# A change to a kernel

A Trainium2 kernel in Tile for eight cores. Each change is traced through the code before it is run; then its result is given, and at the end why.

## The reference

~~~python
import numpy as np
import jax
import jax.numpy as jnp
def _softmax(x, axis=-1):
    return jax.nn.softmax(x, axis=axis)
def _gelu(x):
    return jax.nn.gelu(x, approximate=True)
def _silu(x):
    return jax.nn.silu(x)
def _sigmoid(x):
    return jax.nn.sigmoid(x)
def _layernorm(x, axis=-1, eps=1e-05):
    m = jnp.mean(x, axis=axis, keepdims=True)
    v = jnp.var(x, axis=axis, keepdims=True)
    return (x - m) / jnp.sqrt(v + eps)
def _scatter_add(tgt, idx, src, axis=0):
    return tgt.at[idx].add(src)
def _segment_sum(src, seg, n):
    return jax.ops.segment_sum(src, seg, n)
kernel_name = 'mk_seq_postln_d1_jaxref_r4_9938ad'
def setup_float32(seed: int=0):
    np.random.seed(seed)
    _w = jnp.asarray
    def _L0_attn_setup():
        import jax, jax.numpy as jnp
        import numpy as np
        DIM = 256
        HEADS = 16
        HEAD_DIM = DIM // HEADS
        SCALE = float(HEAD_DIM ** (-0.25))
        ROPE_BASE = 10000.0
        def apply_rope(x):
            B, N, H, D = x.shape
            half = D // 2
            inv_freq = 1.0 / ROPE_BASE ** (jnp.arange(half, dtype=jnp.float32) / half)
            freqs = jnp.arange(N, dtype=jnp.float32)[:, None] * inv_freq[None, :]
            cos = jnp.cos(freqs)[None, :, None, :].astype(x.dtype)
            sin = jnp.sin(freqs)[None, :, None, :].astype(x.dtype)
            x1, x2 = (x[..., :half], x[..., half:])
            return jnp.concatenate([x1 * cos - x2 * sin, x1 * sin + x2 * cos], axis=-1)
        key = jax.random.key(0)
        k1, k2, k3 = jax.random.split(key, 3)
        x = jax.random.normal(k1, (4, 1024, DIM), dtype=jnp.float32)
        w_qkv = jax.random.normal(k2, (DIM, 3 * DIM), dtype=jnp.float32) * 0.02
        w_out = jax.random.normal(k3, (DIM, DIM), dtype=jnp.float32) * 0.02
        return {'x': x, 'w_qkv': w_qkv, 'w_out': w_out}
    _L0_attn_in = _L0_attn_setup()
    def _L0_ffn_setup():
        import jax, jax.numpy as jnp
        import numpy as np
        TOP_K = 32
        TEMPERATURE = 1.0
        PARAM_SCALE = 0.02
        def _compose_weight(logits, A, B):
            vals, idx = jax.lax.top_k(logits, TOP_K)
            w = jax.nn.softmax(vals / TEMPERATURE)
            A_sel = A[idx]
            B_sel = B[idx]
            return jnp.einsum('k,kir,kro->io', w, A_sel, B_sel)
        key = jax.random.key(0)
        ks = jax.random.split(key, 7)
        B, S, D, F, P, R = (2, 256, 256, 1024, 64, 64)
        x = jax.random.normal(ks[0], (B, S, D), dtype=jnp.float32)
        fc1_A = jax.random.normal(ks[1], (P, D, R), dtype=jnp.float32) * PARAM_SCALE
        fc1_B = jax.random.normal(ks[2], (P, R, F), dtype=jnp.float32) * PARAM_SCALE
        fc2_A = jax.random.normal(ks[3], (P, F, R), dtype=jnp.float32) * PARAM_SCALE
        fc2_B = jax.random.normal(ks[4], (P, R, D), dtype=jnp.float32) * PARAM_SCALE
        fc1_logits = jax.random.normal(ks[5], (P,), dtype=jnp.float32)
        fc2_logits = jax.random.normal(ks[6], (P,), dtype=jnp.float32)
        return {'x': x, 'fc1_A': fc1_A, 'fc1_B': fc1_B, 'fc2_A': fc2_A, 'fc2_B': fc2_B, 'fc1_logits': fc1_logits, 'fc2_logits': fc2_logits}
    _L0_ffn_in = _L0_ffn_setup()
    _d = {'L0_attn_x': _L0_attn_in['x'], 'L0_attn_w_qkv': _L0_attn_in['w_qkv'], 'L0_attn_w_out': _L0_attn_in['w_out'], 'L0_ffn_fc1_A': _L0_ffn_in['fc1_A'], 'L0_ffn_fc1_B': _L0_ffn_in['fc1_B'], 'L0_ffn_fc2_A': _L0_ffn_in['fc2_A'], 'L0_ffn_fc2_B': _L0_ffn_in['fc2_B'], 'L0_ffn_fc1_logits': _L0_ffn_in['fc1_logits'], 'L0_ffn_fc2_logits': _L0_ffn_in['fc2_logits']}
    _x0 = _d['L0_attn_x']
    _d['L0_attn_x'] = jax.random.normal(jax.random.fold_in(jax.random.key(0), 1), (8, 1024, 256), dtype=_x0.dtype)
    del _x0
    return _d
def reference_float32(L0_attn_x, L0_attn_w_qkv, L0_attn_w_out, L0_ffn_fc1_A, L0_ffn_fc1_B, L0_ffn_fc2_A, L0_ffn_fc2_B, L0_ffn_fc1_logits, L0_ffn_fc2_logits):
    def _L0_attn_ref(x, w_qkv, w_out):
        import jax, jax.numpy as jnp
        import numpy as np
        DIM = 256
        HEADS = 16
        HEAD_DIM = DIM // HEADS
        SCALE = float(HEAD_DIM ** (-0.25))
        ROPE_BASE = 10000.0
        def apply_rope(x):
            B, N, H, D = x.shape
            half = D // 2
            inv_freq = 1.0 / ROPE_BASE ** (jnp.arange(half, dtype=jnp.float32) / half)
            freqs = jnp.arange(N, dtype=jnp.float32)[:, None] * inv_freq[None, :]
            cos = jnp.cos(freqs)[None, :, None, :].astype(x.dtype)
            sin = jnp.sin(freqs)[None, :, None, :].astype(x.dtype)
            x1, x2 = (x[..., :half], x[..., half:])
            return jnp.concatenate([x1 * cos - x2 * sin, x1 * sin + x2 * cos], axis=-1)
        B, N, D = x.shape
        qkv = x @ w_qkv
        q, k, v = jnp.split(qkv, 3, axis=-1)
        q = q.reshape(B, N, HEADS, HEAD_DIM)
        k = k.reshape(B, N, HEADS, HEAD_DIM)
        v = v.reshape(B, N, HEADS, HEAD_DIM)
        q = apply_rope(q)
        k = apply_rope(k)
        q = jax.nn.elu(q * SCALE) + 1.0
        k = jax.nn.elu(k * SCALE) + 1.0
        qT = jnp.moveaxis(q, 1, 0)
        kT = jnp.moveaxis(k, 1, 0)
        vT = jnp.moveaxis(v, 1, 0)
        kv0 = jnp.zeros((B, HEADS, HEAD_DIM, HEAD_DIM), dtype=q.dtype)
        ks0 = jnp.zeros((B, HEADS, HEAD_DIM), dtype=q.dtype)
        def step(carry, qkv_t):
            kv, ks = carry
            qt, kt, vt = qkv_t
            kv = kv + jnp.einsum('bhd,bhm->bhdm', kt, vt)
            ks = ks + kt
            denom = jnp.maximum(jnp.einsum('bhd,bhd->bh', qt, ks), 1e-06)
            out_t = jnp.einsum('bhd,bhdm->bhm', qt, kv) / denom[..., None]
            return ((kv, ks), out_t)
        _, outT = jax.lax.scan(step, (kv0, ks0), (qT, kT, vT))
        out = jnp.moveaxis(outT, 0, 1).reshape(B, N, D)
        return out @ w_out
    def _L0_ffn_ref(x, fc1_A, fc1_B, fc2_A, fc2_B, fc1_logits, fc2_logits):
        import jax, jax.numpy as jnp
        import numpy as np
        TOP_K = 32
        TEMPERATURE = 1.0
        PARAM_SCALE = 0.02
        def _compose_weight(logits, A, B):
            vals, idx = jax.lax.top_k(logits, TOP_K)
            w = jax.nn.softmax(vals / TEMPERATURE)
            A_sel = A[idx]
            B_sel = B[idx]
            return jnp.einsum('k,kir,kro->io', w, A_sel, B_sel)
        W1 = _compose_weight(fc1_logits, fc1_A, fc1_B)
        W2 = _compose_weight(fc2_logits, fc2_A, fc2_B)
        h = jax.nn.gelu(jnp.einsum('bsd,df->bsf', x, W1))
        return jnp.einsum('bsf,fd->bsd', h, W2)
    x = L0_attn_x
    x = _layernorm(x + _L0_attn_ref(x, L0_attn_w_qkv, L0_attn_w_out), axis=-1)
    x = _layernorm(x + _L0_ffn_ref(x, L0_ffn_fc1_A, L0_ffn_fc1_B, L0_ffn_fc2_A, L0_ffn_fc2_B, L0_ffn_fc1_logits, L0_ffn_fc2_logits), axis=-1)
    return x
_drawn_inputs = setup_float32
def setup_float32(seed=0):
    import zlib
    import numpy as np
    out = dict(_drawn_inputs(seed))
    spreads = {}
    factors = {'L0_attn_w_qkv': 6.397,
     'L0_attn_w_out': 6.432,
     'L0_ffn_fc1_A': 8.0,
     'L0_ffn_fc1_B': 8.0,
     'L0_ffn_fc2_A': 8.0,
     'L0_ffn_fc2_B': 8.0,
     'L0_ffn_fc1_logits': 8.0,
     'L0_ffn_fc2_logits': 8.0}
    for name, (base, spread) in spreads.items():
        noise = np.random.default_rng([zlib.crc32(name.encode()), seed]).standard_normal(out[name].shape)
        drawn = base * np.exp(spread * noise) if base else spread * noise
        out[name] = jnp.asarray(drawn.astype(out[name].dtype))
    for name, factor in factors.items():
        out[name] = (out[name] * factor).astype(out[name].dtype)
    return out
def setup_inputs():
    return {k: jnp.asarray(v).astype(jnp.bfloat16) for k, v in setup_float32(0).items()}
def reference(**inputs):
    out = reference_float32(**{k: v.astype(jnp.float32) for k, v in inputs.items()})
    return jax.tree.map(lambda v: v.astype(jnp.bfloat16), out)
~~~

## The kernel

This version passes the check below.

~~~python
import contextlib
import numpy as np
import ml_dtypes
import concourse.bass as bass
from concourse import mybir
from concourse.libnrt import PhysicalAddress, get_dma_mask_from_physical, logical_to_physical_core_id
F32 = mybir.dt.float32
BF = mybir.dt.bfloat16
U32 = mybir.dt.uint32
ALU = mybir.AluOpType
ACTF = mybir.ActivationFunctionType
AX = mybir.AxisListType
P = 128
NT = 8
D = 256
H = 16
HD = 16
FF = 1024
NR = 8
ALL = ("core_a", "core_b", "hbm")
def input_shard_spec():
    return {
        "L0_attn_x": (ALL, None, None),
        "L0_ffn_fc1_A": (None, "core_a", None),
        "L0_ffn_fc1_B": (None, None, ("core_b", "hbm")),
        "L0_ffn_fc2_A": (None, ALL, None),
    }
C_ID, C_COS, C_SIN = 0, 128, 256
C_SPLIT = 384
C_CAUSAL, C_BLK, C_IOTA, C_LT, C_RQ, C_I = 384, 512, 648, 776, 840, 841
C_END = 842
def _tables():
    scale = float(HD ** (-0.25))
    half = HD // 2
    inv = (1.0 / np.float32(10000.0) ** (np.arange(half, dtype=np.float32) / np.float32(half))).astype(np.float32)
    fr = np.arange(NT * P, dtype=np.float32)[:, None] * inv[None, :]
    cos = np.cos(fr).astype(np.float32) * scale
    sin = np.sin(fr).astype(np.float32) * scale
    bt = np.zeros((P, C_END), np.float32)
    for t in range(NT):
        c, s = cos[t * P:(t + 1) * P], sin[t * P:(t + 1) * P]
        bt[:, C_COS + t * 16:C_COS + t * 16 + 16] = np.concatenate([c, c], 1)
        bt[:, C_SIN + t * 16:C_SIN + t * 16 + 16] = np.concatenate([-s, s], 1)
    bt[:, C_ID:C_ID + P] = np.eye(P)
    j, i = np.meshgrid(np.arange(P), np.arange(P), indexing="ij")
    bt[:, C_CAUSAL:C_CAUSAL + P] = (i >= j)
    for h in range(8):
        bt[h * 16:(h + 1) * 16, C_BLK + h * 17:C_BLK + (h + 1) * 17] = 1.0
    ii = np.arange(P)
    bt[:, C_IOTA:C_IOTA + P] = (ii % 32)[None, :]
    bt[:, C_LT:C_LT + 64] = (np.arange(64)[None, :] < ii[:, None])
    bt[:, C_RQ] = ii // 32
    bt[:, C_I] = ii
    return bt.astype(ml_dtypes.bfloat16)
def send(nc, cc, arm, sem, every, mine, out, t0, n):
    lg = arm.logical
    r = lg % NR
    phys = [logical_to_physical_core_id(lg - r + k, arm.node_id_4, trn_type="TRN2") for k in range(NR)]
    masks = [get_dma_mask_from_physical(p, phys[0]) for p in phys]
    dst = PhysicalAddress.from_phys(phys[0])
    cols = slice(t0 * D, (t0 + n) * D)
    if r:
        cc.remote_dma(every[:, r - 1, cols], mine[:, t0:t0 + n, :].rearrange("p t d -> p (t d)"), remote_sem=sem,
                      pid=dst.pnc, routing_id=dst.rid, dma_engine_mask=masks[r])
    else:
        cc.wait_entry_barrier(synchronizes=[])
        cc.wait_inc(sem, sum(m.bit_count() for m in masks[1:]), acquire=[every[:, :, cols]])
        for t in range(t0, t0 + n):
            nc.sync.dma_start(out=out[1:NR, t * P:(t + 1) * P, :].rearrange("r p d -> p r d"),
                              in_=every[:, :, t * D:(t + 1) * D])
def kernel(tc, ins, outs):
    nc = tc.nc
    x_d, wqkv_d, wout_d = ins["L0_attn_x"], ins["L0_attn_w_qkv"], ins["L0_attn_w_out"]
    a1_d, b1_d = ins["L0_ffn_fc1_A"], ins["L0_ffn_fc1_B"]
    a2_d, b2_d = ins["L0_ffn_fc2_A"], ins["L0_ffn_fc2_B"]
    lg = [ins["L0_ffn_fc1_logits"], ins["L0_ffn_fc2_logits"]]
    out = outs[0]
    bt_d = nc.inline_tensor(_tables(), name="ktab_bf")
    ENG = mybir.EngineType
    CH = [list(range(NR))]
    with (
        tc.sbuf_pool(name="pers", bufs=1) as pp,
        tc.sbuf_pool(name="work", bufs=3) as wp,
        tc.psum_pool(name="ps", bufs=1) as ps,
        contextlib.ExitStack() as es,
    ):
        es.enter_context(tc.manual_schedule(engines={ENG.PE, ENG.Activation, ENG.DVE, ENG.Pool}))
        def S(shape, dt=F32, name="s_ps"):
            return ps.tile(shape, dt, name=name, tag="S", bufs=4)
        def Y(shape, dt=F32, name="y_ps"):
            return ps.tile(shape, dt, name=name, tag="Y", bufs=2)
        def O(shape, dt=F32, name="o_ps"):
            return ps.tile(shape, dt, name=name, tag="O", bufs=1)
        lrow = pp.tile([64, 2, 64], BF, name="lrow")
        cst = pp.tile([P, 3], F32, name="cst")
        ones = pp.tile([64, P], F32, name="ones")
        bt = pp.tile([P, C_END], BF, name="bt")
        x_sb = pp.tile([P, NT, D], BF, name="x_sb")
        wqkv = pp.tile([P, 2, 768], BF, name="wqkv")
        wout = pp.tile([P, 2, D], BF, name="wout")
        xv = x_d[0].rearrange("(t p) d -> p t d", p=P)
        nc.sync.dma_start(out=x_sb[:, 0:2], in_=xv[:, 0:2])
        nc.scalar.dma_start(out=bt[:, 0:C_SPLIT], in_=bt_d[:, 0:C_SPLIT])
        nc.sync.dma_start(out=wqkv[:], in_=wqkv_d.rearrange("(a p) n -> p a n", p=P))
        for s, eng in enumerate((nc.scalar, nc.sync)):
            eng.dma_start(out=lrow[:, s, :], in_=lg[s].rearrange("(o k) -> o k", o=1).to_broadcast([64, 64]))
        nc.scalar.dma_start(out=bt[:, C_SPLIT:C_END], in_=bt_d[:, C_SPLIT:C_END])
        nc.sync.dma_start(out=x_sb[:, 2:4], in_=xv[:, 2:4])
        nc.sync.dma_start(out=x_sb[:, 4:8], in_=xv[:, 4:8])
        nc.sync.dma_start(out=wout[:], in_=wout_d.rearrange("(a p) n -> p a n", p=P))
        ident = bt[:, C_ID:C_ID + P]
        causal = bt[:, C_CAUSAL:C_CAUSAL + P]
        every = pp.tile([P, NR - 1, NT * D], BF, name="every")
        vaug = pp.tile([P, NT, H, 17], BF, name="vaug")
        qx = [pp.tile([P, 2, D], BF, name=f"qx{i}") for i in range(3)]
        nc.gpsimd.memset(cst[:, 2:3], -0.5)
        nc.gpsimd.memset(ones[:], 1.0)
        nc.gpsimd.memset(vaug[:, :, :, 16:17], 1.0)
        for q in qx:
            nc.gpsimd.memset(q[:], 0.0)
        xT = pp.tile([P, 2, NT, P], BF, name="xT")
        qT = pp.tile([P, 2, 2, NT, P], BF, name="qT")
        kT = pp.tile([P, 2, NT, P], BF, name="kT")
        ktok = pp.tile([P, NT, D], BF, name="ktok")
        def xtr(t, tag, eng):
            xt_ps = tag([P, 2, P], BF, name="xt_ps")
            for a in range(2):
                nc.tensor.transpose(xt_ps[:, a, :], x_sb[:, t, a * P:(a + 1) * P], ident)
            eng(out=xT[:, :, t, :], in_=xt_ps[:])
        lcol = pp.tile([64, 2], F32, name="lcol")
        nmax = pp.tile([64, 2], F32, name="nmax")
        gt = pp.tile([64, 2], F32, name="gt")
        eq = pp.tile([64, 2], F32, name="eq")
        rank = pp.tile([64, 2], F32, name="rank")
        ee = pp.tile([64, 2, 2], F32, name="ee")
        esel = pp.tile([64, 2], F32, name="esel")
        junk = pp.tile([64, 6, 64], F32, name="junk")
        perm = pp.tile([64, 2, P], F32, name="perm")
        widx = []
        def topk_a():
            nc.vector.tensor_copy(out=cst[:, 0:2], in_=bt[:, C_RQ:C_RQ + 2])
            for s in range(2):
                nc.vector.scalar_tensor_tensor(out=junk[:, s], in0=lrow[:, s, :], scalar=1.0, in1=ident[0:64, 0:64],
                                               op0=ALU.mult, op1=ALU.mult, accum_out=lcol[:, s:s + 1])
            nc.vector.tensor_reduce(out=nmax[:], in_=lrow[:], axis=AX.X, op=ALU.max, negate=True)
            for s in range(2):
                nc.scalar.activation(out=ee[:, s, 1:2], in_=lcol[:, s:s + 1], func=ACTF.Exp, bias=nmax[:, s:s + 1])
                nc.vector.tensor_copy(out=ee[:, s, 0:1], in_=cst[0:64, 1:2])
                nc.vector.tensor_scalar(out=junk[:, 4 + s], in0=lrow[:, s, :], scalar1=lcol[:, s:s + 1], scalar2=None,
                                        op0=ALU.is_gt, op1=ALU.add, accum_out=gt[:, s:s + 1])
                nc.vector.scalar_tensor_tensor(out=junk[:, 2 + s], in0=lrow[:, s, :], scalar=lcol[:, s:s + 1],
                                               in1=bt[0:64, C_LT:C_LT + 64], op0=ALU.is_equal, op1=ALU.mult,
                                               accum_out=eq[:, s:s + 1])
            nc.vector.tensor_tensor(out=rank[:], in0=gt[:], in1=eq[:], op=ALU.add)
            for s in range(2):
                nc.vector.tensor_scalar(out=perm[:, s, :], in0=bt[0:64, C_IOTA:C_IOTA + P], scalar1=rank[:, s:s + 1],
                                        scalar2=None, op0=ALU.is_equal)
                nc.vector.scalar_tensor_tensor(out=esel[:, s:s + 1], in0=rank[:, s:s + 1], scalar=31.5,
                                               in1=ee[:, s, 1:2], op0=ALU.is_lt, op1=ALU.mult)
        def topk_b():
            pi = O([P, 2, 4], name="pi")
            for s in range(2):
                nc.tensor.matmul(pi[:, s, 0:2], lhsT=perm[:, s, :], rhs=ee[:, s, :], start=True, stop=True)
            for s in range(2):
                nc.tensor.matmul(pi[:, s, 2:3], lhsT=ones[:], rhs=esel[:, s:s + 1], start=True,
                                 stop=True)
            for s in range(2):
                idxa = pp.tile([32, 1], U32, name=f"idxa{s}")
                idxb = pp.tile([P, 1], U32, name=f"idxb{s}")
                rs = pp.tile([P, 1], F32, name=f"rs{s}")
                w = pp.tile([P, 1], F32, name=f"w{s}")
                nc.vector.tensor_copy(out=idxa[:], in_=pi[0:32, s, 0:1])
                nc.vector.tensor_scalar(out=idxb[:], in0=pi[:, s, 0:1], scalar1=4.0, scalar2=cst[:, 0:1],
                                        op0=ALU.mult, op1=ALU.add)
                nc.vector.reciprocal(out=rs[:], in_=pi[:, s, 2:3])
                nc.vector.tensor_tensor(out=w[:], in0=pi[:, s, 1:2], in1=rs[:], op=ALU.mult)
                widx.append((idxa, idxb, w))
        abig, bbig = [], []
        RUN = 8192 - 48
        def gathers():
            for s, (ad, bd) in enumerate(((a1_d, b1_d), (a2_d, b2_d))):
                idxa, idxb, w = widx[s]
                ab = pp.tile([P, 8192], BF, name=f"ab{s}")
                bb = pp.tile([P, 16, 256], BF, name=f"bb{s}")
                for rq in range(4):
                    nc.gpsimd.indirect_dma_start(
                        out=ab[32 * rq:32 * rq + 32, 0:RUN], out_offset=None,
                        in_=ad.rearrange("k d r -> k (d r)"),
                        in_offset=bass.IndirectOffsetOnAxis(ap=idxa[:, 0:1], axis=0),
                        element_offset=rq * 16)
                nc.gpsimd.indirect_dma_start(
                    out=bb[:].rearrange("p a b -> p (a b)"), out_offset=None,
                    in_=bd.rearrange("k (q r) f -> (k q) (r f)", q=4),
                    in_offset=bass.IndirectOffsetOnAxis(ap=idxb[:, 0:1], axis=0))
                abig.append(ab)
                bbig.append(bb)
        tmp = {}
        def qkv(t):
            qk_ps = S([P, 512], name="qk_ps")
            v_ps = Y([P, 256], name="v_ps")
            for a in range(2):
                nc.tensor.matmul(qk_ps[:], lhsT=xT[:, a, t, :], rhs=wqkv[:, a, 0:512], start=(a == 0), stop=(a == 1))
            for a in range(2):
                nc.tensor.matmul(v_ps[:], lhsT=xT[:, a, t, :], rhs=wqkv[:, a, 512:768], start=(a == 0), stop=(a == 1))
            tmp["qkv", t] = (qk_ps, v_ps)
        def evac(t):
            qk_ps, v_ps = tmp.pop(("qkv", t))
            qk = wp.tile([P, 512], BF, name="qk")
            nc.scalar.copy(out=qk[:], in_=qk_ps[:])
            nc.scalar.copy(out=vaug[:, t, :, 0:16], in_=v_ps[:].rearrange("p (h e) -> p h e", h=H))
            tmp["qk", t] = qk
        def rope(t, pool_add):
            qk = tmp.pop(("qk", t))
            ta = wp.tile([P, 512], BF, name="ta")
            tb = wp.tile([P, 512], BF, name="tb")
            cosv = bt[:, C_COS + t * 16:C_COS + t * 16 + 16].unsqueeze(1).to_broadcast([P, 32, 16])
            nc.vector.tensor_tensor(out=ta[:].rearrange("p (h e) -> p h e", e=16),
                                    in0=qk[:].rearrange("p (h e) -> p h e", e=16), in1=cosv, op=ALU.mult)
            qk4 = qk[:].rearrange("p (h u e) -> p h u e", u=2, e=8)
            tb4 = tb[:].rearrange("p (h u e) -> p h u e", u=2, e=8)
            for u in range(2):
                sv = bt[:, C_SIN + t * 16 + u * 8:C_SIN + t * 16 + u * 8 + 8].unsqueeze(1).to_broadcast([P, 32, 8])
                nc.vector.tensor_tensor(out=tb4[:, :, u, :], in0=qk4[:, :, 1 - u, :], in1=sv, op=ALU.mult)
            tt = wp.tile([P, 512], BF, name="tt")
            (nc.gpsimd if pool_add else nc.vector).tensor_tensor(out=tt[:], in0=ta[:], in1=tb[:], op=ALU.add)
            tmp["tt", t] = tt
        def expo(t):
            tt = tmp["tt", t]
            te = wp.tile([P, 512], BF, name="te")
            nc.scalar.activation(out=te[:], in_=tt[:], func=ACTF.Exp)
            tmp["te", t] = te
        def elu(t):
            tt, te = tmp.pop(("tt", t)), tmp.pop(("te", t))
            t1 = wp.tile([P, 512], BF, name="t1")
            nc.vector.tensor_scalar(out=t1[:], in0=tt[:], scalar1=1.0, scalar2=None, op0=ALU.add)
            tu = wp.tile([P, 512], BF, name="tu")
            nc.vector.tensor_scalar(out=tu[:], in0=te[:], scalar1=1.0, scalar2=None, op0=ALU.min)
            q = qx[t % 3]
            for o in range(2):
                def ev(ap):
                    return ap.rearrange("p (g o e) -> p g o e", o=2, e=16)[:, :, o, :]
                nc.vector.tensor_tensor(out=ev(q[:, o, :]), in0=ev(t1[:, 0:256]), in1=ev(tu[:, 0:256]), op=ALU.max)
            nc.vector.tensor_tensor(out=ktok[:, t, :], in0=t1[:, 256:512], in1=tu[:, 256:512], op=ALU.max)
        def qktr(t):
            q = qx[t % 3]
            tr = S([P, 6, P], BF, name="tr_ps")
            for a in range(2):
                for o in range(2):
                    nc.tensor.transpose(tr[:, a * 2 + o, :], q[:, o, a * P:(a + 1) * P], ident)
                nc.tensor.transpose(tr[:, 4 + a, :], ktok[:, t, a * P:(a + 1) * P], ident)
            tmp["tr", t] = tr
        def trevac(t):
            tr = tmp.pop(("tr", t))
            nc.vector.tensor_copy(out=qT[:, :, :, t, :].rearrange("p a o k -> p (a o) k"), in_=tr[:, 0:4, :])
            nc.scalar.copy(out=kT[:, :, t, :], in_=tr[:, 4:6, :])
        def ok(t):
            return 0 <= t < NT
        def a1_period(t):
            if ok(t + 4):
                xtr(t + 4, O, nc.scalar.copy)
            if ok(t + 2):
                qkv(t + 2)
            if ok(t + 1):
                evac(t + 1)
            if ok(t):
                rope(t, t >= 4)
                expo(t)
            if ok(t - 1):
                elu(t - 1)
                qktr(t - 1)
            if ok(t - 2):
                trevac(t - 2)
        x1 = pp.tile([P, NT, D], BF, name="x1")
        eps_nh = cst[:, 2:3]
        def ln_stats(key, src_ps):
            st6 = wp.tile([P, 6], F32, name="st6")
            mv = wp.tile([P, 2], F32, name="mv")
            nc.vector.bn_stats(out=st6[:], in_=src_ps)
            nc.vector.bn_aggr(out=mv[:], in_=st6[:])
            tmp[key] = mv
        def ln_rstd(key, neg):
            mv = tmp[key]
            ve = wp.tile([P, 1], F32, name="ve")
            rstd = wp.tile([P, 1], F32, name="rstd")
            nc.gpsimd.tensor_scalar(out=ve[:], in0=mv[:, 1:2], scalar1=1e-5, scalar2=None, op0=ALU.add)
            nc.gpsimd.tensor_tensor(out=rstd[:], in0=ve[:], in1=eps_nh, op=ALU.pow)
            nmr = None
            if neg:
                nmr = wp.tile([P, 1], F32, name="nmr")
                nc.gpsimd.tensor_scalar(out=nmr[:], in0=mv[:, 0:1], scalar1=rstd[:], scalar2=-1.0, op0=ALU.mult,
                                        op1=ALU.mult)
            tmp[key] = (mv, rstd, nmr)
        def scores(t):
            sc = [S([P, 2, 2, P], name="sc") for _ in range(4)]
            for a in range(2):
                for g in range(4):
                    r = slice(32 * g, 32 * g + 32)
                    nc.tensor.matmul(sc[g][:, a, :, :], lhsT=kT[r, a, t, :], rhs=qT[r, a, :, t, :],
                                     start=(a == 0), stop=(a == 1), skip_group_check=True)
            tmp["sc", t] = sc
        def masks_dve(t, g):
            sc, sT = tmp["sc", t], tmp["sT", t]
            nc.vector.tensor_tensor(
                out=sT[:, g].rearrange("p a o k -> p (a o) k"), in0=sc[g][:].rearrange("p a o k -> p (a o) k"),
                in1=causal.unsqueeze(1).to_broadcast([P, 4, P]), op=ALU.mult)
        def masks_pool(t):
            sc = tmp["sc", t]
            sT = wp.tile([P, 4, 2, 2, P], BF, name="sT")
            for g in (2, 3):
                sr = wp.tile([P, 4, P], BF, name="sr")
                nc.scalar.copy(out=sr[:], in_=sc[g][:].rearrange("p a o k -> p (a o) k"))
                nc.gpsimd.affine_select(out=sT[:, g].rearrange("p a o k -> p (a o) k"), in_=sr[:],
                                        pattern=[[0, 4], [1, P]], compare_op=ALU.is_ge, fill=0.0, base=0,
                                        channel_multiplier=-1)
            tmp["sT", t] = sT
        def state(t):
            if t == 0:
                tmp["st_ps"] = ps.tile([P, 2, 136], F32, name="st_ps", tag="ST", bufs=1)
            for a in range(2):
                nc.tensor.matmul(tmp["st_ps"][:, a, :], lhsT=ktok[:, t, a * P:(a + 1) * P],
                                 rhs=vaug[:, t, a * 8:(a + 1) * 8, :],
                                 start=(t == 0 and a == 0), stop=True, skip_group_check=True)
        def stmask(t):
            st = wp.tile([P, 2, 136], BF, name="st")
            nc.vector.tensor_tensor(out=st[:], in0=tmp["st_ps"][:],
                                    in1=bt[:, C_BLK:C_BLK + 136].unsqueeze(1).to_broadcast([P, 2, 136]), op=ALU.mult)
            tmp["st", t] = st
        def inter(t):
            o_ps = O([P, H, 17], name="o_ps")
            tmp["o", t] = o_ps
            if t == 0:
                return
            st = tmp.pop(("st", t))
            for a in range(2):
                for o in range(2):
                    nc.tensor.matmul(o_ps[:, a * 8:(a + 1) * 8, :], lhsT=qT[:, a, o, t, :], rhs=st[:, a, :],
                                     start=(a == 0 and o == 0), stop=False, skip_group_check=True)
        def pv(t):
            o_ps = tmp["o", t]
            first = t == 0
            sT = tmp.pop(("sT", t))
            for g in (0, 2, 1, 3):
                for a in range(2):
                    for o in range(2):
                        h = a * 8 + 2 * g + o
                        last = (g == 3 and a == 1 and o == 1)
                        nc.tensor.matmul(o_ps[:, h, :], lhsT=sT[:, g, a, o, :], rhs=vaug[:, t, h, :],
                                         start=first, stop=last, skip_group_check=True)
                        first = False
        def den(t):
            dn = wp.tile([P, H], F32, name="dn")
            nc.vector.tensor_scalar(out=dn[:], in0=tmp["o", t][:, :, 16], scalar1=1e-6, scalar2=None, op0=ALU.max)
            tmp["dn", t] = dn
        def rec(t):
            rc = wp.tile([P, H], F32, name="rc")
            nc.vector.reciprocal(out=rc[:], in_=tmp.pop(("dn", t))[:])
            tmp["rc", t] = rc
        def obm(t):
            o_ps = tmp.pop(("o", t))
            ob = wp.tile([P, D], BF, name="ob")
            nc.vector.tensor_tensor(out=ob[:].rearrange("p (h e) -> p h e", e=16), in0=o_ps[:, :, 0:16],
                                    in1=tmp.pop(("rc", t))[:].unsqueeze(2).to_broadcast([P, H, 16]), op=ALU.mult)
            tmp["ob", t] = ob
        def bnst(key, src_ps):
            st6 = wp.tile([P, 6], F32, name="st6")
            nc.vector.bn_stats(out=st6[:], in_=src_ps)
            tmp[key] = st6
        def bnag(key):
            mv = wp.tile([P, 2], F32, name="mv")
            nc.vector.bn_aggr(out=mv[:], in_=tmp[key][:])
            tmp[key] = mv
        def otr(t):
            ob = tmp.pop(("ob", t))
            y = Y([P, 512], name="oy_ps")
            for a in range(2):
                nc.tensor.matmul(y[:, 256 + a * P:256 + (a + 1) * P], lhsT=ob[:, a * P:(a + 1) * P], rhs=ident,
                                 start=True, stop=True, skip_group_check=True)
            oT = wp.tile([P, 256], BF, name="oT")
            nc.scalar.copy(out=oT[:], in_=y[:, 256:512])
            tmp["y", t] = (y, oT)
        def wo(t):
            y, oT = tmp["y", t]
            for a in range(2):
                nc.tensor.matmul(y[:, 0:256], lhsT=oT[:, a * P:(a + 1) * P], rhs=wout[:, a, :], start=(a == 0), stop=False,
                                 skip_group_check=True)
            for a in range(2):
                nc.tensor.matmul(y[:, a * P:(a + 1) * P], lhsT=xT[:, a, t, :], rhs=ident, start=False,
                                 stop=(a == 1), skip_group_check=True)
        def x1norm(t):
            mv, rstd, nmr = tmp.pop(("mva", t))
            y, _ = tmp.pop(("y", t))
            nc.scalar.activation(out=x1[:, t, :], in_=y[:, 0:256], func=ACTF.Identity, bias=nmr[:], scale=rstd[:])
        def a2_period(t, extra_dve=None, extra_act=None, extra_pe=None):
            if ok(t):
                state(t)
                masks_pool(t)
                masks_dve(t, 0)
                masks_dve(t, 1)
            if ok(t + 1):
                scores(t + 1)
            if ok(t - 1):
                den(t - 1)
            if ok(t - 2):
                bnst(("mva", t - 2), tmp["y", t - 2][0][:, 0:256])
            if ok(t - 1):
                rec(t - 1)
            if ok(t - 2):
                bnag(("mva", t - 2))
                ln_rstd(("mva", t - 2), True)
            if ok(t - 1):
                obm(t - 1)
            if ok(t + 1) and t >= 0:
                stmask(t + 1)
            if extra_dve:
                extra_dve()
            if extra_pe:
                extra_pe()
            if ok(t - 1):
                otr(t - 1)
            if extra_act:
                extra_act()
            if ok(t):
                inter(t)
                pv(t)
            if ok(t - 1):
                wo(t - 1)
            if ok(t - 2):
                x1norm(t - 2)
        wmine = pp.tile([P, 512], BF, name="wmine")
        wall = pp.tile([P, NR, 512], BF, name="wall")
        bbs = [pp.tile([P, 16, 256], BF, name=f"bbs{s}") for s in range(2)]
        def bscale(s, q, act):
            r = slice(4 * q, 4 * q + 4)
            if act:
                nc.scalar.activation(out=bbs[s][:, r], in_=bbig[s][:, r], func=ACTF.Copy, scale=widx[s][2][:])
            else:
                nc.vector.tensor_scalar(out=bbs[s][:, r], in0=bbig[s][:, r], scalar1=widx[s][2][:], scalar2=None,
                                        op0=ALU.mult)
        def compose(s, q0, q1):
            if q0 == 0:
                tmp["w_ps"] = Y([P, 256], name="w_ps")
            w_ps = tmp["w_ps"]
            av = abig[s][:].rearrange("p (d r) -> p d r", r=64)
            for r in range(4 * q0, 4 * q1):
                nc.tensor.matmul(w_ps[:], lhsT=av[:, :, r], rhs=bbs[s][:, r, :], start=(r == 0), stop=(r == 15))
            if q1 == 4:
                nc.scalar.copy(out=wmine[:, s * 256:(s + 1) * 256], in_=w_ps[:])
        def wgather():
            with tc.collective(replica_groups=CH, shared_outs=[wall[:]], sems=1) as cc:
                (recv,) = cc.sems
                inc = cc.remote_dma_broadcast_einops(wall[:], wmine[:], remote_sem=recv, repeat="R p f -> S p R f")
                cc.wait_inc(recv, inc, acquire=[wall[:]])
        mine = pp.tile([P, NT, D], BF, name="mine")
        def x1tr(t):
            x1t_ps = O([P, 2, P], BF, name="x1t_ps")
            for a in range(2):
                nc.tensor.transpose(x1t_ps[:, a, :], x1[:, t, a * P:(a + 1) * P], ident)
            x1T = wp.tile([P, 2, P], BF, name="x1T")
            nc.vector.tensor_copy(out=x1T[:], in_=x1t_ps[:])
            tmp["x1T", t] = x1T
        def ffn1(t):
            x1T = tmp["x1T", t]
            hT = wp.tile([P, 8, P], BF, name="hT")
            for hf in range(2):
                h_ps = S([P, 4, P], name="h_ps")
                for j in range(4):
                    ft_i = hf * 4 + j
                    for a in range(2):
                        c0 = (ft_i % 2) * P
                        nc.tensor.matmul(h_ps[:, j, :], lhsT=wall[:, a * 4 + ft_i // 2, c0:c0 + P], rhs=x1T[:, a, :],
                                         start=(j == 0 and a == 0), stop=(a == 1), skip_group_check=True)
                nc.scalar.activation(out=hT[:, hf * 4:(hf + 1) * 4, :], in_=h_ps[:], func=ACTF.Gelu_apprx_tanh)
            tmp["hT", t] = hT
        def ffn2(t):
            x1T, hT = tmp.pop(("x1T", t)), tmp.pop(("hT", t))
            y_ps = Y([P, D], name="y2_ps")
            for f in range(8):
                nc.tensor.matmul(y_ps[:], lhsT=hT[:, f, :], rhs=wall[:, f, 256:512], start=(f == 0), stop=(f == 7))
            tmp["y2", t] = y_ps
        def fnorm(t):
            y_ps = tmp.pop(("y2", t))
            yr = wp.tile([P, D], F32, name="yr")
            nc.vector.tensor_tensor(out=yr[:], in0=y_ps[:], in1=x1[:, t, :], op=ALU.add)
            bnst(("mvf", t), yr[:])
            bnag(("mvf", t))
            ln_rstd(("mvf", t), False)
            mv, rstd, _ = tmp.pop(("mvf", t))
            nc.vector.tensor_scalar(out=mine[:, t, :], in0=yr[:], scalar1=mv[:, 0:1], scalar2=rstd[:],
                                    op0=ALU.subtract, op1=ALU.mult)
        PIECES = [(0, 2), (2, 2), (4, 2), (6, 1), (7, 1)]
        def send_piece(cc, i):
            t0, n = PIECES[i]
            nc.sync.dma_start(out=out[0, t0 * P:(t0 + n) * P, :].rearrange("(t p) d -> p t d", p=P),
                              in_=mine[:, t0:t0 + n, :])
            for arm in tc.SwitchCoreId([ENG.Pool, ENG.SP], n=256):
                send(nc, cc, arm, cc.sems[i], every, mine, out, t0, n)
        xtr(0, Y, nc.vector.tensor_copy)
        xtr(1, Y, nc.scalar.copy)
        qkv(0)
        topk_a()
        evac(0)
        qkv(1)
        topk_b()
        xtr(2, Y, nc.scalar.copy)
        xtr(3, Y, nc.scalar.copy)
        gathers()
        for t in range(0, NT + 2):
            a1_period(t)
        cc2 = None
        EX = {-1: (0, 0), 0: (1, 0), 1: (1, 2)}
        for t in range(-1, NT + 2):
            kw = {}
            if t in EX:
                s, q = EX[t]
                kw["extra_dve"] = lambda s=s, q=q: (bscale(s, q, False), bscale(s, 2, False) if s == 0 else None)
                kw["extra_act"] = lambda s=s, q=q: (bscale(s, q + 1, True), bscale(s, 3, True) if s == 0 else None)
            if t in (0, 2):
                kw["extra_pe"] = lambda s=t // 2: compose(s, 0, 4)
            a2_period(t, **kw)
            if t == 3:
                wgather()
            if t == 7:
                cc2 = es.enter_context(tc.collective(replica_groups=CH, shared_outs=[every[:]], sems=len(PIECES)))
        nxt = 0
        for t in range(-2, NT + 2):
            if ok(t + 2):
                x1tr(t + 2)
            if ok(t + 1):
                ffn1(t + 1)
            if ok(t):
                ffn2(t)
            if ok(t - 1):
                fnorm(t - 1)
            if nxt < len(PIECES) and sum(PIECES[nxt]) <= t:
                send_piece(cc2, nxt)
                nxt += 1
~~~

## The check

Each version is built for the chip and then run in the instruction-level simulator with its race detector on. The run must end, and the outputs must be finite and agree with the reference within bounds. A version can fail by a data race, a semaphore race, a deadlock, NaN or inf, wrong values, a read of memory that it has not written, or a refusal by the build. The simulator fills memory that was never written with NaN and refuses most reads of bytes that still belong to an earlier tile. Tile gives a tile its slot at its first write; tiles of one tag take their slots in the order in which the code first writes them, while other ready work may be reordered; a deadlock over slots is found when the kernel is built. The race detector takes semaphore waits and drains, with what follows from them, as order. Queue order serves between TensorE's matmuls and transposes, except in the row-tile case below; on another engine it does not order a compute instruction's write after an earlier compute instruction's read, whatever the distance. It also counts as data races, when nothing orders them, two engines on one PSUM bank and 32-partition quadrant, reads included; two matmuls from different row tiles of one tiling mode into one bank and quadrant; and two Pool instructions in which different Q7 cores both read or both write the same 16 partitions, the cores being counted from each operand's start partition. A wait on an engine's compute instruction covers its earlier compute instructions. Most reads of SBUF or PSUM bytes last written under another tensor's name are refused, padding included.

## Change 1, to the kernel above

~~~diff
--- before.py
+++ after.py
@@ -87,10 +87,17 @@
         es.enter_context(tc.manual_schedule(engines={ENG.PE, ENG.Activation, ENG.DVE, ENG.Pool}))
         def S(shape, dt=F32, name="s_ps"):
             return ps.tile(shape, dt, name=name, tag="S", bufs=4)
+        ybank = ps.tile([P, 2, 256], F32, name="ybank", tag="Y", bufs=1)
+        ycount = [0]
         def Y(shape, dt=F32, name="y_ps"):
-            return ps.tile(shape, dt, name=name, tag="Y", bufs=2)
+            v = ybank[:, ycount[0] % 2, :]
+            ycount[0] += 1
+            if dt == BF:
+                v = v.bitcast(BF)[:, 0:shape[1] * shape[2]].rearrange("p (a k) -> p a k", a=shape[1])
+            return v
         def O(shape, dt=F32, name="o_ps"):
-            return ps.tile(shape, dt, name=name, tag="O", bufs=1)
+            return ps.tile(shape, dt, name=name, tag="O", bufs=2)
+        tmp = {}
         lrow = pp.tile([64, 2, 64], BF, name="lrow")
         cst = pp.tile([P, 3], F32, name="cst")
         ones = pp.tile([64, P], F32, name="ones")
@@ -158,12 +165,14 @@
                 nc.vector.scalar_tensor_tensor(out=esel[:, s:s + 1], in0=rank[:, s:s + 1], scalar=31.5,
                                                in1=ee[:, s, 1:2], op0=ALU.is_lt, op1=ALU.mult)
         def topk_b():
-            pi = O([P, 2, 4], name="pi")
+            tmp["pi"] = pi = O([P, 2, 4], name="pi")
             for s in range(2):
                 nc.tensor.matmul(pi[:, s, 0:2], lhsT=perm[:, s, :], rhs=ee[:, s, :], start=True, stop=True)
             for s in range(2):
                 nc.tensor.matmul(pi[:, s, 2:3], lhsT=ones[:], rhs=esel[:, s:s + 1], start=True,
                                  stop=True)
+        def topk_c():
+            pi = tmp.pop("pi")
             for s in range(2):
                 idxa = pp.tile([32, 1], U32, name=f"idxa{s}")
                 idxb = pp.tile([P, 1], U32, name=f"idxb{s}")
@@ -194,20 +203,19 @@
                     in_offset=bass.IndirectOffsetOnAxis(ap=idxb[:, 0:1], axis=0))
                 abig.append(ab)
                 bbig.append(bb)
-        tmp = {}
         def qkv(t):
             qk_ps = S([P, 512], name="qk_ps")
             v_ps = Y([P, 256], name="v_ps")
             for a in range(2):
                 nc.tensor.matmul(qk_ps[:], lhsT=xT[:, a, t, :], rhs=wqkv[:, a, 0:512], start=(a == 0), stop=(a == 1))
             for a in range(2):
-                nc.tensor.matmul(v_ps[:], lhsT=xT[:, a, t, :], rhs=wqkv[:, a, 512:768], start=(a == 0), stop=(a == 1))
+                nc.tensor.matmul(v_ps, lhsT=xT[:, a, t, :], rhs=wqkv[:, a, 512:768], start=(a == 0), stop=(a == 1))
             tmp["qkv", t] = (qk_ps, v_ps)
         def evac(t):
             qk_ps, v_ps = tmp.pop(("qkv", t))
             qk = wp.tile([P, 512], BF, name="qk")
             nc.scalar.copy(out=qk[:], in_=qk_ps[:])
-            nc.scalar.copy(out=vaug[:, t, :, 0:16], in_=v_ps[:].rearrange("p (h e) -> p h e", h=H))
+            nc.scalar.copy(out=vaug[:, t, :, 0:16], in_=v_ps.rearrange("p (h e) -> p h e", h=H))
             tmp["qk", t] = qk
         def rope(t, pool_add):
             qk = tmp.pop(("qk", t))
@@ -255,7 +263,7 @@
             nc.scalar.copy(out=kT[:, :, t, :], in_=tr[:, 4:6, :])
         def ok(t):
             return 0 <= t < NT
-        def a1_period(t):
+        def a1_period(t, mid=None):
             if ok(t + 4):
                 xtr(t + 4, O, nc.scalar.copy)
             if ok(t + 2):
@@ -265,6 +273,8 @@
             if ok(t):
                 rope(t, t >= 4)
                 expo(t)
+            if mid:
+                mid()
             if ok(t - 1):
                 elu(t - 1)
                 qktr(t - 1)
@@ -326,20 +336,21 @@
                                     in1=bt[:, C_BLK:C_BLK + 136].unsqueeze(1).to_broadcast([P, 2, 136]), op=ALU.mult)
             tmp["st", t] = st
         def inter(t):
-            o_ps = O([P, H, 17], name="o_ps")
-            tmp["o", t] = o_ps
+            ot = O([P, 512], name="o_ps")
+            tmp["ot", t] = ot
+            tmp["o", t] = o_ps = ot[:, 0:272].rearrange("p (h e) -> p h e", e=17)
             if t == 0:
                 return
             st = tmp.pop(("st", t))
             for a in range(2):
                 for o in range(2):
-                    nc.tensor.matmul(o_ps[:, a * 8:(a + 1) * 8, :], lhsT=qT[:, a, o, t, :], rhs=st[:, a, :],
+                    nc.tensor.matmul(ot[:, a * 136:(a + 1) * 136], lhsT=qT[:, a, o, t, :], rhs=st[:, a, :],
                                      start=(a == 0 and o == 0), stop=False, skip_group_check=True)
         def pv(t):
             o_ps = tmp["o", t]
             first = t == 0
             sT = tmp.pop(("sT", t))
-            for g in (0, 2, 1, 3):
+            for g in (0, 1, 2, 3):
                 for a in range(2):
                     for o in range(2):
                         h = a * 8 + 2 * g + o
@@ -371,37 +382,43 @@
             tmp[key] = mv
         def otr(t):
             ob = tmp.pop(("ob", t))
-            y = Y([P, 512], name="oy_ps")
-            for a in range(2):
-                nc.tensor.matmul(y[:, 256 + a * P:256 + (a + 1) * P], lhsT=ob[:, a * P:(a + 1) * P], rhs=ident,
-                                 start=True, stop=True, skip_group_check=True)
-            oT = wp.tile([P, 256], BF, name="oT")
-            nc.scalar.copy(out=oT[:], in_=y[:, 256:512])
-            tmp["y", t] = (y, oT)
+            ot = tmp.pop(("ot", t))[:, 288:416].bitcast(BF).rearrange("p (a k) -> p a k", a=2)
+            for a in range(2):
+                nc.tensor.transpose(ot[:, a, :], ob[:, a * P:(a + 1) * P], ident)
+            oT = wp.tile([P, 2, P], BF, name="oT")
+            nc.scalar.copy(out=oT[:], in_=ot)
+            tmp["oT", t] = oT
         def wo(t):
-            y, oT = tmp["y", t]
-            for a in range(2):
-                nc.tensor.matmul(y[:, 0:256], lhsT=oT[:, a * P:(a + 1) * P], rhs=wout[:, a, :], start=(a == 0), stop=False,
+            oT = tmp.pop(("oT", t))
+            y = Y([P, 256], name="y_ps")
+            for a in range(2):
+                nc.tensor.matmul(y, lhsT=oT[:, a, :], rhs=wout[:, a, :], start=(a == 0), stop=False,
                                  skip_group_check=True)
             for a in range(2):
                 nc.tensor.matmul(y[:, a * P:(a + 1) * P], lhsT=xT[:, a, t, :], rhs=ident, start=False,
                                  stop=(a == 1), skip_group_check=True)
+            tmp["y", t] = y
         def x1norm(t):
             mv, rstd, nmr = tmp.pop(("mva", t))
-            y, _ = tmp.pop(("y", t))
-            nc.scalar.activation(out=x1[:, t, :], in_=y[:, 0:256], func=ACTF.Identity, bias=nmr[:], scale=rstd[:])
-        def a2_period(t, extra_dve=None, extra_act=None, extra_pe=None):
+            y = tmp.pop(("y", t))
+            nc.scalar.activation(out=x1[:, t, :], in_=y, func=ACTF.Identity, bias=nmr[:], scale=rstd[:])
+        def a2_period(t, mid=None, dve=None, pe=None):
             if ok(t):
-                state(t)
                 masks_pool(t)
                 masks_dve(t, 0)
                 masks_dve(t, 1)
+            if ok(t - 3):
+                x1norm(t - 3)
             if ok(t + 1):
                 scores(t + 1)
+            if mid:
+                mid()
+            if ok(t) and t < NT - 1:
+                state(t)
             if ok(t - 1):
                 den(t - 1)
             if ok(t - 2):
-                bnst(("mva", t - 2), tmp["y", t - 2][0][:, 0:256])
+                bnst(("mva", t - 2), tmp["y", t - 2])
             if ok(t - 1):
                 rec(t - 1)
             if ok(t - 2):
@@ -411,39 +428,30 @@
                 obm(t - 1)
             if ok(t + 1) and t >= 0:
                 stmask(t + 1)
-            if extra_dve:
-                extra_dve()
-            if extra_pe:
-                extra_pe()
+            if dve:
+                dve()
+            if pe:
+                pe()
             if ok(t - 1):
                 otr(t - 1)
-            if extra_act:
-                extra_act()
             if ok(t):
                 inter(t)
                 pv(t)
             if ok(t - 1):
                 wo(t - 1)
-            if ok(t - 2):
-                x1norm(t - 2)
         wmine = pp.tile([P, 512], BF, name="wmine")
         wall = pp.tile([P, NR, 512], BF, name="wall")
-        bbs = [pp.tile([P, 16, 256], BF, name=f"bbs{s}") for s in range(2)]
-        def bscale(s, q, act):
-            r = slice(4 * q, 4 * q + 4)
-            if act:
-                nc.scalar.activation(out=bbs[s][:, r], in_=bbig[s][:, r], func=ACTF.Copy, scale=widx[s][2][:])
-            else:
-                nc.vector.tensor_scalar(out=bbs[s][:, r], in0=bbig[s][:, r], scalar1=widx[s][2][:], scalar2=None,
-                                        op0=ALU.mult)
-        def compose(s, q0, q1):
-            if q0 == 0:
-                tmp["w_ps"] = Y([P, 256], name="w_ps")
+        asc = [pp.tile([P, P, 16], BF, name=f"asc{s}") for s in range(2)]
+        def ascale(s):
+            nc.vector.tensor_scalar(out=asc[s][:], in0=abig[s][:].rearrange("p (d r) -> p d r", r=64)[:, :, 0:16],
+                                    scalar1=widx[s][2][:], scalar2=None, op0=ALU.mult)
+        def compose(s, r0, r1):
+            if r0 == 0:
+                tmp["w_ps"] = O([P, 256], name="w_ps")
             w_ps = tmp["w_ps"]
-            av = abig[s][:].rearrange("p (d r) -> p d r", r=64)
-            for r in range(4 * q0, 4 * q1):
-                nc.tensor.matmul(w_ps[:], lhsT=av[:, :, r], rhs=bbs[s][:, r, :], start=(r == 0), stop=(r == 15))
-            if q1 == 4:
+            for r in range(r0, r1):
+                nc.tensor.matmul(w_ps[:], lhsT=asc[s][:, :, r], rhs=bbig[s][:, r, :], start=(r == 0), stop=(r == 15))
+            if r1 == 16:
                 nc.scalar.copy(out=wmine[:, s * 256:(s + 1) * 256], in_=w_ps[:])
         def wgather():
             with tc.collective(replica_groups=CH, shared_outs=[wall[:]], sems=1) as cc:
@@ -475,12 +483,12 @@
             x1T, hT = tmp.pop(("x1T", t)), tmp.pop(("hT", t))
             y_ps = Y([P, D], name="y2_ps")
             for f in range(8):
-                nc.tensor.matmul(y_ps[:], lhsT=hT[:, f, :], rhs=wall[:, f, 256:512], start=(f == 0), stop=(f == 7))
+                nc.tensor.matmul(y_ps, lhsT=hT[:, f, :], rhs=wall[:, f, 256:512], start=(f == 0), stop=(f == 7))
             tmp["y2", t] = y_ps
         def fnorm(t):
             y_ps = tmp.pop(("y2", t))
             yr = wp.tile([P, D], F32, name="yr")
-            nc.vector.tensor_tensor(out=yr[:], in0=y_ps[:], in1=x1[:, t, :], op=ALU.add)
+            nc.vector.tensor_tensor(out=yr[:], in0=y_ps, in1=x1[:, t, :], op=ALU.add)
             bnst(("mvf", t), yr[:])
             bnag(("mvf", t))
             ln_rstd(("mvf", t), False)
@@ -494,33 +502,35 @@
                               in_=mine[:, t0:t0 + n, :])
             for arm in tc.SwitchCoreId([ENG.Pool, ENG.SP], n=256):
                 send(nc, cc, arm, cc.sems[i], every, mine, out, t0, n)
-        xtr(0, Y, nc.vector.tensor_copy)
-        xtr(1, Y, nc.scalar.copy)
+        xtr(0, O, nc.vector.tensor_copy)
+        xtr(1, O, nc.scalar.copy)
         qkv(0)
         topk_a()
         evac(0)
+        topk_b()
         qkv(1)
-        topk_b()
-        xtr(2, Y, nc.scalar.copy)
-        xtr(3, Y, nc.scalar.copy)
-        gathers()
-        for t in range(0, NT + 2):
-            a1_period(t)
-        cc2 = None
-        EX = {-1: (0, 0), 0: (1, 0), 1: (1, 2)}
-        for t in range(-1, NT + 2):
-            kw = {}
-            if t in EX:
-                s, q = EX[t]
-                kw["extra_dve"] = lambda s=s, q=q: (bscale(s, q, False), bscale(s, 2, False) if s == 0 else None)
-                kw["extra_act"] = lambda s=s, q=q: (bscale(s, q + 1, True), bscale(s, 3, True) if s == 0 else None)
-            if t in (0, 2):
-                kw["extra_pe"] = lambda s=t // 2: compose(s, 0, 4)
-            a2_period(t, **kw)
-            if t == 3:
-                wgather()
-            if t == 7:
-                cc2 = es.enter_context(tc.collective(replica_groups=CH, shared_outs=[every[:]], sems=len(PIECES)))
+        xtr(2, O, nc.scalar.copy)
+        xtr(3, O, nc.scalar.copy)
+        def topk_tail():
+            topk_c()
+            gathers()
+        for t in range(0, NT):
+            a1_period(t, topk_tail if t == 0 else None)
+        a2_period(-1)
+        a1_period(NT)
+        a2_period(0, mid=lambda: a1_period(NT + 1), dve=lambda: ascale(0))
+        a2_period(1, pe=lambda: compose(0, 0, 8), dve=lambda: ascale(1))
+        a2_period(2, pe=lambda: compose(0, 8, 16))
+        a2_period(3, pe=lambda: compose(1, 0, 8))
+        a2_period(4, pe=lambda: compose(1, 8, 16))
+        wgather()
+        a2_period(5)
+        a2_period(6)
+        a2_period(7)
+        cc2 = es.enter_context(tc.collective(replica_groups=CH, shared_outs=[every[:]], sems=len(PIECES)))
+        a2_period(8)
+        a2_period(9)
+        a2_period(10)
         nxt = 0
         for t in range(-2, NT + 2):
             if ok(t + 2):
~~~

### Trace

1. Hunks in order.
- Tag Y: two rotating tiles become one tile `ybank` of [P, 2, 256] F32, handed out as halves by `ycount`. Tag O goes from 1 buffer to 2. `tmp` moves up.
- `topk_b` splits: the PE part stays, the DVE readers of `pi` become `topk_c`.
- `qkv`/`evac` take an AP for `v_ps`. `a1_period` gains `mid`.
- `inter` takes a full-bank `ot` [P, 512] and views columns 0:272 as [16, 17]. The `pv` order changes.
- `otr` transposes into `ot[:, 288:416]` viewed as BF; `wo` writes a Y half; `x1norm` moves one period later.
- `state` moves after `scores`, and is skipped at t=7.
- `bscale`/`bbs` go; `ascale`/`asc` scale A instead; `compose` uses tag O in halves of 8.
- `ffn2`/`fnorm` take APs. The driver interleaves the a1 tail with a2 and adds a2_period(10).

2. Space. PSUM: S 4 + Y 1 (2·256·4 = 2048 B) + O 2 + ST 1 = 8 banks, exactly full. `ot` is 512·4 = 2048 B, one bank. SBUF: `bbs` was 2·8192 B and `asc` is 2·128·16·2 = 8192 B, so use shrinks. Fits.

3. Do the Y halves get overwritten early? Calls: `qkv` 0..7 take halves 0,1,0,1,..., `wo` 0..7 continue at count 8 (half 0), `ffn2` at count 16 (half 0).
- a1: `qkv(2)` rewrites half 0 in a1_period(0); `evac(0)` was emitted before. Middle: `qkv(5)` in a1_period(3) takes half 1; `evac(3)`, its last reader, is in a1_period(2).
- a2: `wo(u)` runs in period u+1, `bnst` in u+2, `x1norm(u)` early in u+3, and `wo(u+2)`, on the same half, at the end of u+3. `x1norm` precedes it.
- ffn: `ffn2(t+1)` follows `fnorm(t-1)` in the loop. No half is lost.

4. Does a start=True in one half damage the other? The Trainium skill's PSUM page says the flag clears bits, not data, over the whole bank. Damage needs a group open in the other half. The v_ps pair, the four `wo` matmuls and the eight of `ffn2` are each emitted back to back on PE, and PE runs in program order, so no second group opens in between. In `wo`, the first matmul starts over all 256 columns, and the xT matmuls add with start=False. Data of a finished half stays readable.

5. Bank conflict inside `ybank`: `qkv(2)` writes half 0 while `evac(1)` reads half 1; in period u+3 ACT's `x1norm(u)` and DVE's `bnst(u+1)` read opposite halves. Both halves are one tile, and Tile serializes any same-bank pair of two engines within a tensor, reads too. The edges go in program order, costing time only.

6. Do O slots deadlock? Writes in order: xt0, xt1, pi, xt2, xt3, xt4... `pi` is read by `topk_c` in the `mid` of a1_period(0), after xt2, xt3 and xt4 are emitted. If xt3 must take pi's slot, PE stops until `topk_c`. DVE before `topk_c` has `topk_a` and `rope(0)`; `rope(0)` needs `qk(0)` from `evac(0)`, which ACT has ahead of the xt2 and xt3 copies, and which needs only `qkv(0)`. So `topk_c` runs without xt3. No cycle.

7. O in a2. Period 0: ot(0). Period 1: w_ps (`compose(0, 0, 8)`) takes the second slot, `otr(0)` finishes ot(0), then ot(1) follows the oT copy. Period 2: `compose(0, 8, 16)` ends with the ACT copy, freeing a slot; `otr(1)`; ot(2). Period 3: the second w_ps takes a slot after ot(1) is done; ot(3) follows ot(2). Period 4: freed again. Never do three live tiles need slots with a reader behind the waiting writer. The half-done w_ps group sits alone in its bank, so its bits survive the interval.

8. S slots with the new interleaving. Before a2_period(-1) tr(6) is outstanding; `scores(0)` needs four slots, so its fourth waits for `trevac(6)`, emitted later in a1_period(8). DVE reaches it through `elu(7)` (inputs from `expo(7)` and the Pool add, both earlier); ACT directly. Neither needs scores. Then `qktr(7)` waits on readers of `scores(0)`: the masks of a2_period(0), which follow `trevac(6)` on ACT and DVE and need nothing of tr(7). `scores(1)` takes three slots and its fourth waits on `trevac(7)` in `mid`, reached on DVE after the masks and on ACT after the sr copies. Every chain ends.

9. `inter`/`pv`: `ot[:, a*136:(a+1)*136]` matches st[:, a, :] of 136, and 8·17 = 136. The first matmul starts and clears the bank; a=1 finds clear bits and overwrites; `pv` adds. At t=0 `pv` starts with h=0, and other heads overwrite. g=3 is still last in (0, 1, 2, 3), so the `last` flag is right.

10. `otr`: 128 fp32 words viewed as 256 BF, [2, 128], starting at byte 1152, 4-byte aligned, even unit-step runs, so each element lands. Output dtype equals input dtype. The transpose clears the bank's bits, but o_ps is finished: `ob` depends on `obm`, which read it. `oT` holds [channel, a, token], the same values as the old identity matmul.

11. `state`: state(0) starts at a=0, and a=1 overwrites. `stmask(t+1)` follows `state(t)` in period t, and the last use is stmask(7) in period 6, after state(6). Skipping state(7) removes a sum nobody reads.

12. `ascale` reads columns up to 127·64+15 = 8143, and RUN = 8144, so every byte read was gathered. The weight is per partition, and the contraction runs over partitions, so scaling A equals scaling B apart from bf16 rounding. asc[0] is written in period 0, asc[1] in period 1; first uses are periods 1 and 3. `wmine` is complete in period 4 before `wgather()`.

13. Tail: period 8 does `wo(7)`, period 9 `bnst(7)`, period 10 `x1norm(7)`; x1tr follows. `mv`, `rstd`, `nmr` have two live of three buffers, since `x1norm(u)` precedes the next allocation. `tmp` exists before `topk_b`, and each popped key is set once.

14. Weighing: no fault was found. The riskiest new access is the shared `ybank`, with PE writing one half beside ACT or DVE reading the other; the single line `ybank = ps.tile(...)` makes it one tensor, which Tile serializes by bank. Next is the S hand-over at `scores(0)`, closed by `trevac(6)` not depending on it. The `.bitcast(BF)` view on an AP rests on the builder, which is not printed. The forecast is a pass.

Verdict before the run: it passes the check (chance of passing: 80 in 100).

### Result

The version passed the check.

## Why change 1 passed

A near version gave wrong values:

~~~text
AssertionError: relative error 1.429776e-01 > 2e-2
assert 0.14297763875259106 < 0.02
~~~

From that version to this one:

~~~diff
--- before.py
+++ after.py
@@ -134,5 +134,5 @@
             for a in range(2):
                 nc.tensor.transpose(xt_ps[:, a, :], x_sb[:, t, a * P:(a + 1) * P], ident)
-            eng(out=xT[:, :, t, :], in_=xt_ps)
+            eng(out=xT[:, :, t, :], in_=xt_ps[:])
         lcol = pp.tile([64, 2], F32, name="lcol")
         nmax = pp.tile([64, 2], F32, name="nmax")
@@ -266,5 +266,5 @@
         def a1_period(t, mid=None):
             if ok(t + 4):
-                xtr(t + 4, Y, nc.scalar.copy)
+                xtr(t + 4, O, nc.scalar.copy)
             if ok(t + 2):
                 qkv(t + 2)
@@ -503,6 +503,6 @@
             for arm in tc.SwitchCoreId([ENG.Pool, ENG.SP], n=256):
                 send(nc, cc, arm, cc.sems[i], every, mine, out, t0, n)
-        xtr(0, Y, nc.vector.tensor_copy)
-        xtr(1, Y, nc.scalar.copy)
+        xtr(0, O, nc.vector.tensor_copy)
+        xtr(1, O, nc.scalar.copy)
         qkv(0)
         topk_a()
@@ -510,6 +510,6 @@
         topk_b()
         qkv(1)
-        xtr(2, Y, nc.scalar.copy)
-        xtr(3, Y, nc.scalar.copy)
+        xtr(2, O, nc.scalar.copy)
+        xtr(3, O, nc.scalar.copy)
         def topk_tail():
             topk_c()
~~~

The place most easily broken is `v = ybank[:, ycount[0] % 2, :]`. A rotating Y tile waited for a free slot. Here each call takes the next half by parity, whether or not a later `evac` still has to read it. Tile orders the accesses as written, so an early overwrite is neither a race nor a stall, but finite wrong data. This rule comes from the code.

In the passing version Y serves only `qkv`, `wo` and `ffn2`. `qkv(t+2)` therefore takes the half that `evac(t)` has already read, and `evac(t+1)` reads the other. The `O` in `xtr(t + 4, O, nc.scalar.copy)` and in `xtr(3, O, nc.scalar.copy)` keeps the parity right.

In the near version the transposes drew from Y too. `qkv(1)` took half 1, and `xtr(3, Y, nc.scalar.copy)` took half 1 again before `evac(1)`. In `a1_period(0)`, `xtr(4)` took half 0 and `qkv(2)` half 1, so `evac(1)` copied the values of `qkv(2)`. Likewise `evac(2)`, `evac(3)` and `evac(4)` read those of `qkv(3)`, `qkv(4)` and `qkv(5)`. Four of eight V tiles were wrong, which fits `1.429776e-01 > 2e-2`. The original was protected by tile release: xt3 could take the slot freed by xt2.

On a chip. No chip run of this version is shown, and a pass in the simulator leaves that open.

The trace in hindsight. The forecast was right. Step 3 decided it: walking `ycount` against the `evac` and `x1norm` readers closes the real risk.

Step 13 has two false statements. "two live of three buffers": `x1norm(u)` is written before the next `bnag` and `ln_rstd`, so one is live. "each popped key is set once": `("mva", t)` is set three times, by `bnst`, `bnag` and `ln_rstd`. Neither affects the outcome.

Step 14 named bank sharing as the riskiest access; the near run shows that reuse order by parity was the fragile point. The `.bitcast(BF)` doubt rested on the unprinted builder; the pass settles that it builds and gives right values in the simulator. The pass also settles the slot hand-overs of steps 6 to 8.

To carry over. When rotating tiles are replaced by one tile indexed by a call counter, list every caller in written order and check that the last read of each half is written before the next call of the same parity.
